# A change to a kernel

A Trainium2 kernel in raw Bass. Each change is traced through the code before it is run; then its result is given, and at the end why.

## The inputs

The reference program's inputs, by name, type and shape:

~~~text
L0_attn_x: float32 [4, 2048, 256]
L0_attn_Wq: float32 [256, 256]
L0_attn_Wk: float32 [256, 256]
L0_attn_Wv: float32 [256, 256]
L0_attn_Wb: float32 [16, 256]
L0_attn_Wo: float32 [256, 256]
L0_attn_conv_q: float32 [256, 4]
L0_attn_conv_k: float32 [256, 4]
L0_attn_conv_v: float32 [256, 4]
L0_attn_o_norm_w: float32 [16]
L0_ffn_gate_w: float32 [32, 256]
L0_ffn_gate_bias: float32 [32]
L0_ffn_expert_gate: float32 [32, 128, 256]
L0_ffn_expert_up: float32 [32, 128, 256]
L0_ffn_expert_down: float32 [32, 256, 128]
L0_ffn_shared_gate: float32 [256, 256]
L0_ffn_shared_up: float32 [256, 256]
L0_ffn_shared_down: float32 [256, 256]
L1_attn_A_log: float32 [16]
L1_attn_B: float32 [16, 256]
L1_attn_C: float32 [256, 16]
L1_attn_D: float32 [256]
L1_attn_W_delta: float32 [256, 256]
L1_attn_b_delta: float32 [256]
L1_ffn_weight: float32 [256, 256]
L1_ffn_bias: float32 [256]
~~~

## The kernel

This version passes the check below. Parts that the changes do not touch are left out, as marked.

~~~python
import concourse.bass as bass
from concourse import mybir
from contextlib import ExitStack
import itertools
B, D, H, HD = 4, 256, 16, 16
P = 128
G = D // P
TB = 128
CH = 32
NC = TB // CH
N = B * TB
KC = 4
# ... lines 13 to 20 left out
ROW = D + 3 * TOPK
# ... lines 22 to 36 left out
        bank = banks[turn % len(banks)]
# ... lines 38 to 42 left out
        bank, use = self.place[name, i]
# ... lines 44 to 46 left out
        bank, use = self.place[name, i]
# ... lines 48 to 54 left out
    def wait(self, engine, back=0):
# ... lines 56 to 64 left out
def stages(j, NB):
    on = {s: j + ahead for s, ahead in (("A", 2), ("B", 1), ("C", 0), ("P", -1)) if 0 <= j + ahead < NB}
    if "P" in on and on["P"] + 1 in (NB * 11 // 16, NB):
        on["H"] = int(on["P"] + 1 == NB)
    return on
def network_kernel(nc, x, wproj, wo, wdelta, wb_state, wgate, wc_state, wshared, wexp, wquant, sel,
# ... lines 71 to 121 left out
    with ExitStack() as ctx:
# ... lines 123 to 129 left out
        identity = sb("identity", [P, P])
# ... lines 131 to 168 left out
        zeros = sb("zeros", [P, 2 * ROW])
# ... lines 170 to 173 left out
        w_proj = sb1("w_proj", [P, G, 4, D])
# ... lines 175 to 185 left out
        a_c = sb1("a_c", [P, CH, 2 * H])
        tu = sb1("tu", [P, 2, CH, CH])
        tmp = sb1("tmp", [P, 2 * 240])
        tt = sb1("tt", [P, 2, CH, 2 * H])
        pt = sb1("pt", [P, 2, NC, H, CH])
# ... lines 191 to 208 left out
        before = sb1("before", [P, P])
# ... lines 210 to 214 left out
        o_rs = sb1("o_rs", [P, NC * H])
        xT1 = sb1("xT1", [P, G, N])
        stats, mv, std, off = ({ph: sb1(f"{name}_{ph}", [P, NC] + tail) for ph in ("pre", "route")}
# ... lines 218 to 267 left out
        for ph in ("tail", "quant"):
            for room, name, tail in ((stats, "stats", [6]), (mv, "mv", [2]), (std, "std", []), (off, "off", [])):
                room[ph] = sb(f"{name}_{ph}", [P, NC] + tail)
        ps = ctx.enter_context(nc.psum_tensor("ps", [P, 8, 512], F32))
        ST, AP, RU, QP = 3, 4, 6, 7
# ... lines 273 to 280 left out
        s_var, s_ln, s_std, s_off, s_xn = ({ph: sem(f"{name}_{ph}") for ph in PHASES}
# ... lines 282 to 286 left out
        s_ready = sem("s_ready")
        s_wqr = sem("s_wqr")
        s_hist = sem("s_hist")
        s_conv = sem("s_conv")
        s_silu = sem("s_silu")
        s_sq = sem("s_sq")
        s_n2s = sem("s_n2s")
        s_nln = sem("s_nln")
        s_norm = sem("s_norm")
        s_kn = sem("s_kn")
        s_prod = sem("s_prod")
        s_nq = sem("s_nq")
        s_kne = sem("s_kne")
        s_ap = sem("s_ap")
        s_apf = sem("s_apf")
        s_tt = sem("s_tt")
        s_r = sem("s_r")
        s_qs = sem("s_qs")
        s_kt = sem("s_kt")
        s_bv = sem("s_bv")
        s_oT = sem("s_oT")
        s_rev = sem("s_rev")
        s_tr = sem("s_tr")
        s_uev = sem("s_uev")
        s_ku = sem("s_ku")
        s_pu = sem("s_pu")
        s_sev = sem("s_sev")
        s_oev = sem("s_oev")
        s_osq = sem("s_osq")
        s_ored = sem("s_ored")
        s_oln = sem("s_oln")
        s_orn = sem("s_orn")
        s_on = sem("s_on")
        s_took = sem("s_took")
        s_idx = sem("s_idx")
        s_diag = sem("s_diag")
        s_route = sem("s_route")
        s_x1 = sem("s_x1")
        s_scat = [sem(f"s_scat{n}") for n in range(UNDER)]
        s_dA, s_dB, s_dP, s_dT = (sem(f"s_d{n}") for n in "ABPT")
        s_tabf = sem("s_tabf")
        s_tab = sem("s_tab")
        s_ztab = sem("s_ztab")
        s_zero = sem("s_zero")
        s_ends = [sem(f"s_ends{h}") for h in range(HALVES)]
        s_xt = [sem(f"s_xt{n}") for n in range(NX)]
        s_wr = [sem(f"s_wr{n}") for n in range(NW)]
        s_2s = sem("s_2s")
        s_ys = [sem(f"s_ys{n}") for n in range(NY)]
        s_yg = [sem(f"s_yg{n}") for n in range(NG)]
        s_comb = sem("s_comb")
        s_spi = sem("s_spi")
        s_sp = sem("s_sp")
        s_da = sem("s_da")
        s_hs = sem("s_hs")
        s_store = [sem(f"s_store{n}") for n in range(2)]
        s_d3, s_dq, s_dR = sem("s_d3"), sem("s_dq"), sem("s_dR")
        constants = ((identity[:], ident), (a_log[:], alog),
                     (o_norm[:], onorm), (w_proj[:], wproj), (conv_w[:], convw), (ones_head[:], heads),
                     (w_o[:], wo), (w_gate[:], wgate), (gbias_row[:], gbrow), (lower_tri[:], lower),
                     (w_shared[:], wshared), (bias_row[:, 0:D], brow[0:1, :]),
                     (bias_row[:, D:2 * D], brow[0:1, :]),
                     (ones_mean[:], mean), (b_delta[:], bdelta))
        later = ((qa0.rearrange("p (o d) -> p o d", d=D), wquant), (w_delta[:], wdelta), (w_bs[:], wb_state), (d_diag[:].rearrange("p k d -> p (k d)"), drow))
        later += tuple((w_cs[32 * b:32 * b + 32, :], wc_state[32 * b:32 * b + 32, b * D:(b + 1) * D])
                           for b in range(B))
        ALL_CONST = 16 * len(constants)
        ALL_LATER = 16 * len(later)
        CHUNKS = NC * NB
        SENT = NC * TOPK
        def scattered(engine, n):
            for m in range(UNDER):
                engine.wait_ge(s_scat[m], 16 * ((n + UNDER - 1 - m) // UNDER))
        block = ctx.enter_context(nc.Block())
        def quad(b):
            return slice(32 * b, 32 * b + 32)
        def by_quadrant(dram, sbuf):
            for b in range(B):
                yield dram[b].rearrange("(c t) d -> t c d", t=CH), sbuf[quad(b)]
        @block.tensor
        def _(pe):
            pe.wait_ge(s_const, ALL_CONST)
            pe.wait_ge(s_ready, 1)
            pe.matmul(ps[:, ST, 0:D], identity[:], zeros[:, 0:D], start=True, stop=True)
            def into(name, i):
                bank, use = ring.take(name, i, tile_banks.get(name, banks))
                if use:
                    pe.wait_ge(s_xe[bank], use)
                return bank
            def done(last, bank):
                last.then_inc(s_xf[bank], 1)
            banks, tile_banks = (0, 1, 2), TILE_BANKS
            def turn_rows(name, i, src, *gs):
                for g in gs or range(G):
                    bank = into(f"{name}{g}", i)
                    for c in range(NC):
                        last = pe.transpose(ps[:, bank, c * P:(c + 1) * P], src[:, c, g * P:(g + 1) * P],
                                            identity[:])
                    done(last, bank)
            def pairs(i, c):
                pe.wait_ge(s_kne, 2 * (i + 1))
                pe.wait_ge(s_nq, i + 1)
                pe.wait_ge(s_apf, NC * i + c)
                for b in range(B):
                    for e in range(2):
                        for g in range(G):
                            at = slice(b * TB + c * CH, b * TB + (c + 1) * CH)
                            for q in range(4):
                                last = pe.matmul(ps[quad(q), AP + g, b * 128 + e * 64:b * 128 + e * 64 + 64],
                                                 kne[quad(q), e, g, at], nq[quad(q), i % 2, :, g, at],
                                                 start=True, stop=True)
                last.then_inc(s_ap, 1)
            def from_state(j, c):
                n = NC * j + c
                pe.wait_ge(s_nq, j + 1)
                pe.wait_ge(s_sev, n + 1)
                if n:
                    pe.wait_ge(s_uev, n)
                    pe.wait_ge(s_oev, n)
                for kind, bank in ((0, RU), (1, QP)):
                    for g in range(G):
                        for b in range(B):
                            for q in range(4):
                                last = pe.matmul(ps[quad(q), bank, 32 * (4 * g + b):32 * (4 * g + b) + 32],
                                                 nq[quad(q), j % 2, kind, g, b * TB + c * CH:b * TB + (c + 1) * CH],
                                                 s_sb[quad(q), g, b, :], start=kind == 0 or (g == 0 and b == 0),
                                                 stop=kind == 0, skip_group_check=kind == 1)
# ... lines 414 to 419 stand in the diff
                pe.wait_ge(s_tt, 2 * j + c // 2 + 1)
                for u in range(H):
                    for q in range(4):
# ... lines 423 to 428 stand in the diff
                pe.wait_ge(s_uev, n + 1)
                pe.wait_ge(s_kt, j + 1)
                for g in range(G):
                    for b in range(B):
                        for q in range(4):
                            last = pe.matmul(ps[quad(q), ST, 32 * (4 * g + b):32 * (4 * g + b) + 32],
                                             kt[quad(q), j % 2, g, b, c, :],
                                             u_sb[quad(q), 32 * (4 * g + b):32 * (4 * g + b) + 32],
                                             start=False, stop=True, skip_group_check=True)
                last.then_inc(s_ku, 1)
            def to_output(j, c):
                n = NC * j + c
                pe.wait_ge(s_uev, n + 1)
                pe.wait_ge(s_apf, n + 1)
                for u in range(H):
                    for q in range(4):
# ... lines 445 to 450 stand in the diff
                turn_rows("XT", i, xn, g)
            def project(i, *ns):
                for n in ns:
                    w, g = n // G, n % G
                    ring.emptied(pe, "XT0", i)
                    ring.emptied(pe, "XT1", i)
                    bank = into(f"PROJ{n}", i)
                    for k in range(G):
                        last = pe.matmul(ps[:, bank, :], w_proj[:, k, w, g * P:(g + 1) * P], xT[:, k, :],
                                         start=k == 0, stop=k == G - 1)
                    done(last, bank)
            def norms(i, *ns):
                for n in ns:
                    bank = into(f"NORM{n}", i)
                    pe.wait_ge(s_sq, 4 * i + n + 1)
                    done(pe.matmul(ps[:, bank, :], ones_head[:], sq[:, n, :], start=True, stop=True), bank)
            def attention(p, *ms):
                pe.wait_ge(s_oT, p + 1)
                for m in ms:
                    bank = into(f"WO{m}", p)
                    for c in (2 * m, 2 * m + 1):
                        for k in range(G):
                            last = pe.matmul(ps[:, bank, (c % 2) * D:(c % 2 + 1) * D], oT[:, k, c * P:(c + 1) * P],
                                             w_o[:, k, :], start=k == 0, stop=k == G - 1)
                    done(last, bank)
            def route_turn(p, g):
                pe.wait_ge(s_xn["route"], p + 1)
                turn_rows("RT", p, xn_r[:, p % NR, :, 0:D], g)
            def logits(p):
                bank = into("LG", p)
                ring.emptied(pe, "RT0", p)
                ring.emptied(pe, "RT1", p)
                for c in range(NC):
                    for k in range(G):
                        last = pe.matmul(ps[:, bank, c * E:(c + 1) * E], xT1[:, k, c * P:(c + 1) * P],
                                         w_gate[:, k, :], start=k == 0, stop=k == G - 1)
                done(last, bank)
            def shared_up(p, name, part, n):
                ring.emptied(pe, "RT0", p)
                ring.emptied(pe, "RT1", p)
                bank = into(f"{name}{n}", p)
                for k in range(G):
                    at = part * G * EI + k * EI
                    last = pe.matmul(ps[:, bank, :], w_shared[:, n, at:at + EI], xT1[:, k, :],
                                     start=k == 0, stop=k == G - 1)
                done(last, bank)
            def shared_down(p):
                ring.emptied(pe, "SU0", p)
                ring.emptied(pe, "SU1", p)
                for m in range(2):
                    bank = into(f"SD{m}", p)
                    for c in (2 * m, 2 * m + 1):
                        for n in range(SHARED):
                            last = pe.matmul(ps[:, bank, (c % 2) * D:(c % 2 + 1) * D], h_s[:, n, c * P:(c + 1) * P],
                                             w_shared[:, n, 2 * G * EI:], start=n == 0, stop=n == SHARED - 1)
                            if c == 2 * m + 1 and n == SHARED - 1:
                                done(last, bank)
                            yield
            def ranks(p):
                pe.wait_ge(s_took, p + 1)
                bank = into("RK", p)
                pe.matmul(ps[:, bank, 0:NC * E], before[:], took[:].rearrange("p c e -> p (c e)"),
                          start=True, stop=False)
                done(pe.matmul(ps[:, bank, 0:NC * E], ones_all[:], macc[:, 0:NC, :].rearrange("p c e -> p (c e)"),
                               start=False, stop=True), bank)
            def tables(h):
                bank = into("CN", h)
                done(pe.matmul(ps[:, bank, 0:E], ones_all[:], macc[:, NC, :], start=True, stop=True), bank)
                if h:
                    slots(2)
                pe.wait_ge(s_tabf, h + 1)
                bank = into("TB", h)
                done(pe.transpose(ps[0:8, bank, 0:P], tab_f[:].rearrange("p w q -> p (w q)"), identity[:]), bank)
                pe.wait_ge(s_diag, h + 1)
                bank = into("BC", h)
                done(pe.matmul(ps[:, bank, 0:NQ * P], ones_all[:], diag[:].rearrange("p q n -> p (q n)"),
                               start=True, stop=True), bank)
            for j in range(-2, NB):
                on = stages(j, NB)
                a, b_, p = on.get("A"), on.get("B"), on.get("P")
# ... lines 531 to 536 stand in the diff
                for _ in down:
                    pass
                if C:
                    solved(j, 0)
                if Bs:
                    pairs(b_, 1)
                if Ps:
                    attention(p, 0)
                    attention(p, 1)
                if Bs:
                    pairs(b_, 2)
                if C:
                    to_state(j, 0)
                if A:
                    input_turn(a, 0)
                    input_turn(a, 1)
                if Bs:
                    pairs(b_, 3)
                if Ps:
                    route_turn(p, 1)
                if A:
                    project(a, 2)
                if C:
                    to_output(j, 0)
                if A:
                    project(a, 3)
                if C:
                    from_state(j, 1)
                if A:
                    project(a, 0)
                    project(a, 5)
                if Ps:
                    route_turn(p, 0)
                if A:
                    project(a, 1)
                if C:
                    solved(j, 1)
                if Ps:
                    shared_up(p, "SG", 0, 0)
                if C:
                    to_state(j, 1)
                if Ps:
                    shared_up(p, "SU", 1, 0)
                if C:
                    to_output(j, 1)
                if A:
                    project(a, 7)
                    project(a, 4)
                if Ps:
                    shared_up(p, "SG", 0, 1)
                if C:
                    from_state(j, 2)
                if Ps:
                    logits(p)
                    shared_up(p, "SU", 1, 1)
                if C:
                    solved(j, 2)
                if A:
                    project(a, 6)
                if C:
                    to_state(j, 2)
                    to_output(j, 2)
                if A:
                    norms(a, 0)
                if C:
                    from_state(j, 3)
                if A:
                    norms(a, 1)
                    norms(a, 3)
                    norms(a, 2)
                if C:
                    solved(j, 3)
# ... lines 609 to 614 stand in the diff
                    tables(on["H"])
            def turn_tile(t):
                pe.wait_ge(s_xt[t % NX], 16 * (t // NX + 1))
                bank = into("T", t)
                for k in range(G):
                    for r in range(parts(t)):
                        last = pe.transpose(ps[:, bank, k * TILE + r * P:k * TILE + (r + 1) * P],
                                            xt[:, t % NX, r, k * P:(k + 1) * P], identity[:])
                done(last, bank)
            def up_tile(t):
                w = weights_of[t]
                pe.wait_ge(s_wr[w % NW], 16 * (w // NW + 1))
                ring.emptied(pe, "T", t)
                bank = into("GU", t)
                wide = parts(t) * P
                for half in range(2):
                    for k in range(G):
                        at = half * G * EI + k * EI
                        last = pe.matmul(ps[:, bank, half * TILE:half * TILE + wide], wr[:, w % NW, at:at + EI],
                                         xT2[:, t % NH, k, 0:wide], start=k == 0, stop=k == G - 1)
                done(last, bank)
            def down_tile(t):
                ring.emptied(pe, "GU", t)
                bank = into("YT", t)
                for r in range(parts(t)):
                    last = pe.matmul(ps[:, bank, r * D:(r + 1) * D], h2[:, t % NH, r * P:(r + 1) * P],
                                     wr[:, weights_of[t] % NW, 2 * G * EI:], start=True, stop=True)
                done(last, bank)
            def slots(n):
                for _ in range(n):
                    t = next(tiles, None)
                    if t is None:
                        return
                    if t < NT:
                        up_tile(t)
                    if t >= LAG:
                        down_tile(t - LAG)
                    if t + LEAD < NT:
                        turn_tile(t + LEAD)
            p = NB - 1
            pe.wait_ge(s_sev, CHUNKS + 1)
            pe.wait_ge(s_apf, CHUNKS)
            pe.wait_ge(s_uev, CHUNKS)
            pe.wait_ge(s_oev, CHUNKS)
            tiles = iter(range(NT + LAG))
            for _ in shared_down(p - 1):
                pass
            for t in range(LEAD):
                turn_tile(t)
            slots(2)
            attention(p, 0)
            attention(p, 1)
            slots(3)
            route_turn(p, 1)
            route_turn(p, 0)
            slots(1)
            shared_up(p, "SG", 0, 0)
            shared_up(p, "SU", 1, 0)
            shared_up(p, "SG", 0, 1)
            logits(p)
            shared_up(p, "SU", 1, 1)
            slots(4)
            ranks(p)
            for _ in shared_down(p):
                pass
            slots(4)
            tables(1)
            tile_banks = ALONE_BANKS
            slots(NTH[0] - EARLY)
            tile_banks = TILE_BANKS
            def delta_turns(i):
                pe.wait_ge(s_xn["tail"], i + 1)
                turn_rows("XT3", i, xa)
            def deltas(i):
                ring.emptied(pe, "XT30", i)
                ring.emptied(pe, "XT31", i)
                for g in range(G):
                    bank = into(f"DP{g}", i)
                    for k in range(G):
                        last = pe.matmul(ps[:, bank, :], w_delta[:, k, g * P:(g + 1) * P], xT3[:, k, :],
# ... lines 695 to 717 left out
            def quant_rows(i, *ms):
                for m in ms:
                    bank = into(f"QO{m}", i)
                    pe.matmul(ps[:, bank, :], ones_all[0:1, :], bias_row[0:1, :], start=True, stop=False,
                              skip_group_check=True)
# ... lines 723 to 727 left out
                    for c in (2 * m, 2 * m + 1):
                        for k in range(G):
                            last = pe.matmul(ps[:, bank, (c % 2) * D:(c % 2 + 1) * D],
                                             quantT[:, k, c * P:(c + 1) * P], w_quant[:, k, :],
                                             start=False, stop=True, skip_group_check=True)
                    done(last, bank)
            def skips(i):
                for m in range(2):
                    bank = into(f"Y{m}", i)
                    for c in (2 * m, 2 * m + 1):
                        for k in range(G):
                            at = (c % 2) * D + k * P
                            pe.matmul(ps[:, bank, at:at + P], xT3[:, k, c * P:(c + 1) * P], d_diag[:, k, :],
                                      start=c % 2 == 0 and k == 0, stop=False, skip_group_check=True)
            def outputs(i):
                pe.wait_ge(s_hs, i + 1)
                for m in range(2):
                    bank = ring.place[f"Y{m}", i][0]
                    for c in (2 * m, 2 * m + 1):
                        for b in range(B):
                            last = pe.matmul(ps[quad(b), bank, (c % 2) * D:(c % 2 + 1) * D],
                                             hs[quad(b), c * CH:(c + 1) * CH], w_cs[quad(b), :],
                                             start=False, stop=True, skip_group_check=True)
                    done(last, bank)
            pe.wait_ge(s_wqr, 1)
            for g in range(G):
                bank = into(f"WQ{g}", 0)
                for n in range(G):
                    last = pe.transpose(ps[:, bank, n * P:(n + 1) * P],
                                        qa0[:, n * D + g * P:n * D + (g + 1) * P], identity[:])
# ... lines 758 to 797 left out
        def _(sp):
# ... lines 799 to 819 left out
            for h in range(HALVES):
                sp.dma_start(xs[h][E * CAP:E * CAP + TILE, :].rearrange("(p r) d -> p (r d)", r=2), zeros[:])\
                    .then_inc(s_zero, 16)
            def clear_end(h, e):
                sp.wait_ge(s_ztab, h + 1)
                at = sp.value_load(ztab[0:1, h, e:e + 1], min_val=0, max_val=ROWS - TILE)
                sp.dma_start(xs[h][bass.ds(at, P), :], zeros[:, 0:ROW]).then_inc(s_ends[h], 16)
# ... lines 827 to 864 left out
            def slots(n):
                for _ in range(n):
# ... lines 867 to 928 left out
        def _(pool):
# ... lines 930 to 961 left out
            for j in range(2, NB):
                for w, (products, begun, room) in enumerate(wide_products(j)):
# ... lines 964 to 966 left out
                    for _ in range(room):
# ... lines 968 to 986 left out
        def _(act):
# ... lines 988 to 1026 left out
            def new_rows(j, c):
# ... lines 1028 to 1031 left out
                nc.scalar.activation(o[:, j % 2, :, c].rearrange("p g b m -> p g (b m)"),
                                     ps[:, QP, 0:D].rearrange("p (g n) -> p g n", g=G), ACT.Copy).then_inc(s_oev, 1)
            def new_values(j, c):
# ... lines 1035 to 1039 left out
                nc.scalar.activation(u_sb[:], ps[:, RU, D:2 * D], ACT.Copy).then_inc(s_uev, 1)
# ... lines 1041 to 1206 left out
            def slots(n):
                for _ in range(n):
# ... lines 1209 to 1312 left out
        def _(dve):
# ... lines 1314 to 1378 left out
            V.memset(zeros[:], 0.0).then_inc(s_init, 1)
# ... lines 1380 to 1397 left out
            sI.did(V.tensor_reduce(eye[:], identity[:].rearrange("p (q t) -> p t q", t=CH), AX.X, ALU.add))
            sI.did(V.tensor_reduce(s_mask[:], ones_head[:].rearrange("p (q t) -> p t q", t=2 * HD), AX.X, ALU.add))
            sI.did(V.tensor_tensor_scan(upto[:], ones_all[:], identity[:], zero_col[:], ALU.mult, ALU.add))
# ... lines 1401 to 1404 left out
            sI.did(V.tensor_tensor(before[:], upto[:], identity[:], ALU.subtract))
# ... lines 1406 to 1484 left out
            def pair_tiles(i, c):
# ... lines 1486 to 1491 left out
                sB.did(V.tensor_tensor(a_c[:, :, (c % 2) * H:(c % 2 + 1) * H],
                                       got[:, :, 0, :].rearrange("p u t -> p t u"),
                                       m_strict[:].unsqueeze(2).broadcast_to([P, CH, H]), ALU.mult))
                V.tensor_tensor(pt[:, i % 2, c], got[:, :, 1, :], m_incl[:].unsqueeze(1).broadcast_to([P, H, CH]),
# ... lines 1496 to 1520 left out
            def right_side(j, c):
# ... lines 1522 to 1524 left out
                V.tensor_tensor(r_sb[:].rearrange("p (n m) -> p n m", m=2 * HD),
                                ps[:, RU, 0:D].rearrange("p (n m) -> p n m", m=2 * HD),
                                bv[:, j % 2, :, :, c, :].rearrange("p g b m -> p (g b) m"), ALU.add).then_inc(s_rev, 1)
            def new_state(j, c):
# ... lines 1529 to 1531 left out
                V.tensor_tensor(s_sb[:].rearrange("p g b m -> p (g b) m"),
                                ps[:, ST, 0:D].rearrange("p (n m) -> p n m", m=2 * HD),
# ... lines 1534 to 1538 left out
            def head_norm(p):
# ... lines 1540 to 1542 left out
                V.tensor_tensor(rows, rows, o_rs[:].unsqueeze(2).broadcast_to([P, NC * H, HD]), ALU.mult)\
# ... lines 1544 to 1657 left out
            def tables(h):
# ... lines 1659 to 1728 left out
                V.tensor_tensor(diag[:], identity[:].unsqueeze(1).broadcast_to([P, NQ, P]),
# ... lines 1730 to 1757 left out
            for j in range(-2, NB):
# ... lines 1759 to 1842 left out
                if "H" in on:
                    tables(on["H"])
# ... lines 1845 to 1872 left out
            def slots(n):
                for _ in range(n):
# ... lines 1875 to 1905 left out
            for p in range(NB):
                if p == NB - 1:
                    dve.wait_ge(s_later, ALL_LATER)
                    V.tensor_tensor(d_diag[:], d_diag[:], identity[:].unsqueeze(1).broadcast_to([P, G, P]), ALU.mult)\
# ... lines 1910 to 2006 left out
def kernel(**inputs):
# ... lines 2008 to 2018 left out
    ct = np.zeros((B, 32, B, D), np.float32)
# ... lines 2020 to 2062 left out
~~~

## The check

Each version is built for the chip and then run in the instruction-level simulator with its race detector on. The run must end, and the outputs must be finite and agree with the reference within bounds. A version can fail by a data race, a semaphore race, a deadlock, NaN or inf, wrong values, a read of memory that it has not written, or a refusal by the build. The simulator fills memory that was never written with NaN and refuses most reads of bytes that still belong to an earlier tile.

## Change 1, to the kernel above

~~~diff
--- before.py
+++ after.py
@@ -414,6 +414,13 @@
                     if kind == 0:
                         last.then_inc(s_r, 1)
                 last.then_inc(s_qs, 1)
+            def busy_ahead(n):
+                for _ in range(n):
+                    pe.matmul(ps[:, RU, 0:D], identity[:], w_proj[:, 0, 0, :], start=True, stop=True)
+            def busy_behind(n):
+                for _ in range(n):
+                    pe.matmul(ps[:, QP, D:2 * D], identity[:], w_proj[:, 0, 0, :], start=False, stop=True,
+                              skip_group_check=True)
             def solved(j, c):
                 n = NC * j + c
                 pe.wait_ge(s_rev, n + 1)
@@ -423,6 +430,8 @@
                         last = pe.matmul(ps[quad(q), RU, D + u * HD:D + (u + 1) * HD],
                                          tt[quad(q), c // 2, :, (c % 2) * H + u],
                                          r_sb[quad(q), u * HD:(u + 1) * HD], start=True, stop=True)
+                    if u == H // 2:
+                        busy_ahead(1)
                 last.then_inc(s_tr, 1)
             def to_state(j, c):
                 n = NC * j + c
@@ -445,6 +454,8 @@
                         last = pe.matmul(ps[quad(q), QP, u * HD:(u + 1) * HD], pt[quad(q), j % 2, c, u, :],
                                          u_sb[quad(q), u * HD:(u + 1) * HD], start=False, stop=True,
                                          skip_group_check=True)
+                    if u == H // 2:
+                        busy_ahead(1)
                 last.then_inc(s_pu, 1)
             def input_turn(i, g):
                 pe.wait_ge(s_xn["pre"], i + 1)
@@ -531,6 +542,8 @@
                 A, Bs, C, Ps = a is not None, b_ is not None, "C" in on, p is not None
                 down = shared_down(j - 2) if j >= 2 else iter(())
                 if C:
+                    if j:
+                        busy_ahead(3)
                     from_state(j, 0)
                 if Bs:
                     pairs(b_, 0)
@@ -609,6 +622,7 @@
                 if Ps:
                     ranks(p)
                 if C:
+                    busy_behind(2)
                     to_output(j, 3)
                     to_state(j, 3)
                 if "H" in on:
~~~

### Trace

1. Hunks in order.
 - `busy_ahead(n)` is new: n matmuls into `ps[:, RU, 0:D]` (bank 6, columns 0..255), `start=True`, reading `identity` and `w_proj[:, 0, 0, :]`.
 - `busy_behind(n)` is new: n matmuls into `ps[:, QP, D:2 * D]` (bank 7, columns 256..511), `start=False`, same operands.
 - `solved` gains one `busy_ahead` after the q loop of u = 8.
 - `to_output` gains one at u = 8.
 - The main loop gains `busy_ahead(3)` before `from_state(j, 0)` for j > 0.
 - The main loop gains `busy_behind(2)` before `to_output(j, 3)`.
 - No semaphore, wait or increment changes.

2. Operand legality. `identity` is [128, 128] and `w_proj` is [P, G, 4, D], so `w_proj[:, 0, 0, :]` is [128, 256]. The product is 128 partitions by 256 fp32 columns, 1 KiB, inside one 2 KiB bank. `project` already uses `w_proj` as an operand, and `pe.matmul(ps[:, ST, 0:D], identity[:], zeros[:, 0:D], ...)` already uses `identity` as the stationary one. Before the loop PE passes `pe.wait_ge(s_const, ALL_CONST)`, and `(w_proj[:], wproj)` is in `constants`. Both operands are therefore written before the first dummy matmul.

3. Could the one in `solved` destroy R before the Vector engine has taken it? Take j = 0, c = 0, n = 0. `from_state` fills RU 0:256 and signals `s_r`. `right_side` reads it into `r_sb` and increments `s_rev`. `solved` begins with `pe.wait_ge(s_rev, n + 1)`, which is 1 here. The dummy write comes after that wait, and the remaining u = 9..15 matmuls read `r_sb`, not PSUM. R in the bank is dead by then.

4. Does `start=True` in the middle of `solved` spoil U? The Trainium skill on PSUM says such a matmul clears written-bits, not data, over the whole bank in the quadrants written. U occupies RU 256:512 in pieces of HD = 16 columns, each by one matmul with `start=True, stop=True`. No piece accumulates, so u = 0..8 keep their data. `new_values` reads `ps[:, RU, D:2 * D]`, and its producer signal `s_tr` is on `last`, the u = 15, q = 3 matmul. `busy_ahead` does not rebind the outer `last`. TensorE matmuls complete in program order, so the signal also covers the dummy.

5. Is any engine reading bank 6 during that dummy? The previous U read, n-1, was awaited in `from_state` by `pe.wait_ge(s_uev, n)`. This chunk's R read is covered by `s_rev`. The ScalarE U read has not begun, since `s_tr` is not yet raised. For j = 5, c = 2, n = 22: uev >= 22 and rev >= 23 hold. Bank 6 belongs to PE alone.

6. Dummy in `to_output`. It follows `pe.wait_ge(s_uev, n + 1)`, so ScalarE has finished reading U of this n. R of this n was read before `solved`. The next R is written by `from_state` of n+1, which comes later on PE in all printed positions: `to_output(j, 0)` then `from_state(j, 1)`, `to_output(j, 1)` then `from_state(j, 2)`, `to_output(j, 2)` then `from_state(j, 3)`, `to_output(j, 3)` then `from_state(j+1, 0)` in the next trip. The P accumulation in bank 7 uses `start=False`; would its bits be lost? The dummy's zero region is bank 6 only, so bank 7's bits stand.

7. Three dummies before `from_state(j, 0)`. For j = 1 the previous PE chunk work is `to_output(0, 3)` and `to_state(0, 3)`, both having waited `s_uev` >= 4. The R read of n = 3 was passed as `s_rev` >= 4. Nothing of bank 6 is outstanding, although the waits inside `from_state(1, 0)` come afterwards. The `if j:` leaves out j = 0, and for j = NB-1 the same count is NC*(NB-1). `from_state` kind 0 then overwrites with `start=kind == 0`, true for every piece, so no dummy value is added into R.

8. `busy_behind(2)` at n = 4j+3. Bank 7 then holds the partial Q result in columns 0:256. `start=False` leaves its bits alone, which matters because `to_output` accumulates onto it. Columns 256:512 had their bits cleared by the (g = 0, b = 0) starts of `from_state(j, 3)`, one per quadrant q = 0..3. The first dummy overwrites and the second adds, giving finite values nobody reads: `new_rows` takes `ps[:, QP, 0:D]`. Is ScalarE still reading bank 7 for n-1? `from_state(j, 3)` waited `pe.wait_ge(s_oev, n)`. The read for n itself follows `s_pu`, on the last matmul of `to_output`. No collision.

9. Row tiles. The PSUM page warns that TensorE writes from different row tiles into one bank and quadrant can collide. The dummies use all 128 rows, the neighbours use 32-row tiles at (q, q). `skips` followed by `outputs` into one Y bank has the same full-then-quadrant shape, though that alone proves nothing about the chip. The full-height matmul occupies every row group, so it is not a second tile running beside a quadrant matmul; the skill describes concurrency between tiles with distinct row groups. No fault follows here.

10. Group checks: the `busy_ahead` matmuls open and close their own group and bank 6 has none open; `busy_behind` passes `skip_group_check=True`, as the QP accumulators do.

11. Lifetime of `w_proj`. Its last original read is `project` at j = NB-3, as "A" is j+2. The dummies read it also at j = NB-2 and NB-1. Could later weights already be loaded over that room? `w_proj` comes from `sb1`, whose definition, and the gating of the `later` and tile loads, are left out. Other `sb1` tensors (`xT1`, `before`, `o_rs`) are used for p = NB-1, with `xT1` and `before` used after the main loop. The room is thus not released as a whole at the last `project`. A separate early reuse of `w_proj` alone appears in no printed line.

12. After the loop, `pe.wait_ge(s_uev, CHUNKS)` and `s_oev` still guard reuse of banks 6 and 7 against ScalarE, and the dummies precede later PE writes in program order.

13. Weighing. Every PSUM write lands in columns that are dead or unused, and no written-bits needed by an accumulation are cleared. The riskiest new PSUM access is the `RU` write inside `solved`, closed by `pe.wait_ge(s_rev, n + 1)`. The residue is the longer life of `w_proj`, where an overlay would appear as a data race. The printed lines support a pass.

Verdict before the run: it passes the check (chance of passing: 77 in 100).

### Result

The version passed the check. It also gave the right result on a Trainium2 chip.

## Why change 1 passed

A near version failed with a data race:

~~~text
PsumBankConflict: PSUM bank conflict (core 0): PE WRITE(ps) and the earlier DVE READ(ps) both use PSUM bank 3, partitions 0-31, and nothing orders them: the earlier instruction is DVE instruction #210 and engine PE is only synchronized with DVE instructions through #209.
Prior Instruction I-50450 : DVE TensorTensor wait:S[s_qs]>=1 out=[dt.float32@s_sb_set:[[256, 128], [1, 256]]] in=[dt.float32@ps_set+1536:[[4096, 128], [1, 256]], dt.float32@s_mask_set:[[32, 128], [0, 8], [1, 32]]] op=AluOpType.mult  update:S[s_sev]++1
[cut]
~~~

From that version to this one:

~~~diff
--- before.py
+++ after.py
@@ -368,5 +368,5 @@
             pe.wait_ge(s_const, ALL_CONST)
             pe.wait_ge(s_ready, 1)
-            pe.matmul(ps[:, ST, :], identity[:], zeros[:, 0:2 * D], start=True, stop=True)
+            pe.matmul(ps[:, ST, 0:D], identity[:], zeros[:, 0:D], start=True, stop=True)
             def into(name, i):
                 bank, use = ring.take(name, i, tile_banks.get(name, banks))
@@ -415,7 +415,10 @@
                         last.then_inc(s_r, 1)
                 last.then_inc(s_qs, 1)
-            def keep_busy(n):
+            def busy_ahead(n):
                 for _ in range(n):
-                    pe.matmul(ps[:, ST, D:2 * D], identity[:], w_proj[:, 0, 0, :], start=False, stop=True,
+                    pe.matmul(ps[:, RU, 0:D], identity[:], w_proj[:, 0, 0, :], start=True, stop=True)
+            def busy_behind(n):
+                for _ in range(n):
+                    pe.matmul(ps[:, QP, D:2 * D], identity[:], w_proj[:, 0, 0, :], start=False, stop=True,
                               skip_group_check=True)
             def solved(j, c):
@@ -429,5 +432,5 @@
                                          r_sb[quad(q), u * HD:(u + 1) * HD], start=True, stop=True)
                     if u == H // 2:
-                        keep_busy(1)
+                        busy_ahead(1)
                 last.then_inc(s_tr, 1)
             def to_state(j, c):
@@ -453,5 +456,5 @@
                                          skip_group_check=True)
                     if u == H // 2:
-                        keep_busy(1)
+                        busy_ahead(1)
                 last.then_inc(s_pu, 1)
             def input_turn(i, g):
@@ -540,5 +543,6 @@
                 down = shared_down(j - 2) if j >= 2 else iter(())
                 if C:
-                    keep_busy(3)
+                    if j:
+                        busy_ahead(3)
                     from_state(j, 0)
                 if Bs:
@@ -619,5 +623,5 @@
                     ranks(p)
                 if C:
-                    keep_busy(2)
+                    busy_behind(2)
                     to_output(j, 3)
                     to_state(j, 3)
~~~

The dummies need a PSUM bank that no other engine is reading, whatever the columns. The Trainium skill's PSUM page gives the unit as bank × quadrant.

The near version wrote `ps[:, ST, D:2 * D]`, bank 3. The message names the other side: the DVE multiply reading bank 3 from column 0 into `s_sb`, waiting `s_qs` >= 1 and raising `s_sev`, so `new_state(0, 0)`. The PE write is not identified; likely it is `keep_busy(1)` in `to_output(0, 0)`. That follows `to_state(0, 0)`, while the `s_sev` wait covering the read stands only in the later `from_state(0, 1)`.

Here that dummy writes bank 6. Its readers are finished: the R read by `pe.wait_ge(s_rev, n + 1)` in `solved`, the U read by `pe.wait_ge(s_uev, n + 1)` in `to_output`. The three dummies before `from_state(j, 0)` inherit those waits from `solved(j-1, 3)` and `to_output(j-1, 3)`.

The easiest place to break is before `to_output(j, 3)`. `solved(j, 3)` has raised `s_tr`, so ScalarE may be reading bank 6, and no `s_uev` wait for this n has passed. `busy_behind` therefore uses bank 7, whose last read `pe.wait_ge(s_oev, n)` covers. Its `start=False` keeps the written-bits of the partial Q sum.

The trace in hindsight. The forecast was right. Steps 5 to 8 decided it: they pair each dummy with the waits that retire earlier reads of banks 6 and 7, and the counts recompute (n = 22 gives `s_uev` >= 22 and `s_rev` >= 23; j = 1 inherits 4 and 4). Step 8 did not say why bank 6 would be unsafe there. Swapping the helpers would race there and also before `from_state(j, 0)`, where ScalarE may still be reading bank 7 for the previous chunk and the `s_oev` wait stands only inside `from_state(j, 0)`. Step 11 rested on left-out lines about `sb1` and later loads; the simulator pass settles that doubt for the overlay of `w_proj`. Step 9's argument that a full-height matmul cannot run beside a quadrant one was an inference; the right result on the chip supports it without proving it.

To carry over. When filler matmuls are added, check for each call site that every other engine's last read of that PSUM bank, any columns, is already awaited on PE. Check too that its start flag clears no written-bits of an open accumulation in that bank.
